# A change to a kernel

A Trainium2 kernel in Tile for eight cores. Each change is traced through the code before it is run; then its result is given, and at the end why.

## The inputs

From the reference program:

~~~python
kernel_name = 'mk_seq_preln_d1_jaxref_r8_eccf03'
~~~

The reference program's inputs, by name, type and shape, before any split over the cores:

~~~text
L0_attn_hidden_states: bfloat16 [1, 1024, 512]
L0_attn_qkv_w: bfloat16 [12288, 512]
L0_attn_out_w: bfloat16 [512, 4096]
L0_attn_gate_w: bfloat16 [4096, 512]
L0_attn_norm_w: bfloat16 [4096]
L0_ffn_W_gate: bfloat16 [512, 8]
L0_ffn_b_gate: bfloat16 [8]
L0_ffn_W_e: bfloat16 [8, 512, 512]
L0_ffn_b_e: bfloat16 [8, 512]
~~~

## The kernel

This version passes the check below.

~~~python
import numpy as np
import ml_dtypes
from concourse import mybir
import concourse.bass as bass
F32 = mybir.dt.float32
BF16 = mybir.dt.bfloat16
F16 = mybir.dt.float16
ACT = mybir.ActivationFunctionType
OP = mybir.AluOpType
ENG = mybir.EngineType
GROUPS = [list(range(8))]
AX = ("core_a", "core_b", "hbm")
H = 4
C = 128
NCH = 8
EPS = 1e-5
PF = 528
def input_shard_spec():
    return {
        "L0_attn_qkv_w": (AX, None),
        "L0_attn_out_w": (None, AX),
        "L0_attn_gate_w": (AX, None),
        "L0_attn_norm_w": (AX,),
    }
def _tables():
    heads = 32
    base = 1.0 / 2.0 ** (8.0 / heads)
    factor = 1.0 - 1 / (32 - 1 + 1e-05) + 1e-05
    slope = (base ** (np.arange(heads) + 1.0)) * factor
    i = np.arange(C)
    diff = i[None, :] - i[:, None]
    mask = np.where(diff[None] >= 0, np.exp(-slope[:, None, None] * np.maximum(diff, 0)[None]), 0.0)
    kdec = np.exp(-slope[:, None] * (C - 1 - i)[None])
    qdec = np.exp(-slope[:, None] * (i + 1)[None])
    bd = np.exp(-slope * C)
    tab = np.zeros((8, 128, H * C + 8), np.float32)
    qd = np.zeros((8, 128, H * C), np.float32)
    for r in range(8):
        hs = slice(r * H, r * H + H)
        tab[r, :, : H * C] = mask[hs].transpose(1, 0, 2).reshape(128, H * C)
        tab[r, :, H * C : H * C + H] = kdec[hs].T
        tab[r, :, H * C + H :] = bd[hs][None]
        qd[r] = qdec[hs].reshape(1, H * C)
    p = np.arange(128)
    selr = np.zeros((128, 2, 2, 16), np.float32)
    for c in range(2):
        selr[:, c, c, :] = p[:, None] % 16 == np.arange(16)[None]
    selr = selr.reshape(128, 2, 32)
    same = (p[:, None] % 32 == np.arange(32)[None]).astype(np.float32)
    cb = np.concatenate(
        [np.eye(128, dtype=np.float32), selr.reshape(128, 64), np.tile(selr, (1, 1, 4)).reshape(128, 256), same], 1)
    avg = 0.25 * (p[:, None] % 32 == p[None] % 32)
    m8 = 0.5 * (np.arange(8)[None] % 4 == (p // 32)[:, None])
    cf = np.concatenate([avg, m8, -avg], 1).astype(np.float32)
    return tab, qd.astype(ml_dtypes.bfloat16), cb.astype(ml_dtypes.bfloat16), cf, np.eye(128).astype(np.float16)
def kernel(tc, ins, outs):
    nc = tc.nc
    x = ins["L0_attn_hidden_states"]
    qkv_w, out_w = ins["L0_attn_qkv_w"], ins["L0_attn_out_w"]
    gate_w, norm_w = ins["L0_attn_gate_w"], ins["L0_attn_norm_w"]
    w_gate, b_gate = ins["L0_ffn_W_gate"], ins["L0_ffn_b_gate"]
    w_e, b_e = ins["L0_ffn_W_e"], ins["L0_ffn_b_e"]
    out = outs[0]
    tab_np, qd_np, cb_np, cf_np, i16_np = _tables()
    tab_d = nc.inline_tensor(tab_np, name="dectab")
    qd_d = nc.inline_tensor(qd_np, name="qdectab")
    cb_d = nc.inline_tensor(cb_np, name="cbtab")
    cf_d = nc.inline_tensor(cf_np, name="cftab")
    i16_d = nc.inline_tensor(i16_np, name="i16tab")
    with (
        tc.sbuf_pool(name="const", bufs=1) as cp,
        tc.sbuf_pool(name="work", bufs=2) as wp,
        tc.psum_pool(name="pp", bufs=2) as pp,
        tc.psum_pool(name="pa", bufs=1) as pa,
    ):
        cb = cp.tile([128, 480], BF16, name="cb")
        ident = cb[:, 0:128]
        selr = cb[:, 128:192].rearrange("p (c m) -> p c m", c=2)
        selr4 = cb[:, 192:448].rearrange("p (c m) -> p c m", c=2)
        same = cb[:, 448:480]
        cf = cp.tile([128, 264], F32, name="cf")
        avg, m8, navg = cf[:, 0:128], cf[:, 128:136], cf[:, 136:264]
        id16 = cp.tile([128, 128], F16, name="id16")
        xr = x[0].rearrange("(q c p) d -> q p c d", p=128, c=2)
        xt = [cp.tile([128, 2, 512], BF16, name=f"xt{q}") for q in range(4)]
        wn = [cp.tile([128, H, 512], BF16, name=f"wn{t}") for t in range(4)]
        own = cp.tile([128, 4, 512], BF16, name="own")
        qkv_r = qkv_w[:, :].rearrange("(h t d) k -> t d h k", t=3, d=128)
        nc.sync.dma_start(out=xt[0][:, 0, :], in_=xr[0][:, 0, :])
        nc.scalar.dma_start(out=xt[0][:, 1, :], in_=xr[0][:, 1, :])
        nc.sync.dma_start(out=cb[:], in_=cb_d[:, :])
        nc.scalar.dma_start(out=wn[1][:, 0:2, :], in_=qkv_r[1][:, 0:2, :])
        nc.sync.dma_start(out=wn[1][:, 2:4, :], in_=qkv_r[1][:, 2:4, :])
        nc.scalar.dma_start(out=id16[:], in_=i16_d[:, :])
        nc.sync.dma_start(out=wn[0][:], in_=qkv_r[0])
        nc.scalar.dma_start(out=wn[2][:], in_=qkv_r[2])
        nc.sync.dma_start(out=wn[3][:], in_=gate_w[:, :].rearrange("(h d) k -> d h k", d=128))
        nc.sync.dma_start(out=xt[1][:], in_=xr[1])
        pid = nc.sync.partition_id()
        tab = cp.tile([128, H * C + 8], F32, name="tab")
        nc.sync.dma_start(out=tab[:], in_=tab_d[bass.ds(pid, 1), :, :].rearrange("r p f -> (r p) f"))
        nw = cp.tile([128, H], BF16, name="nw")
        with nc.allow_non_contiguous_dma(reason="512 norm weights"):
            nc.sync.dma_start(out=nw[:], in_=norm_w[:].rearrange("(h d) -> d h", d=128))
        nc.sync.dma_start(out=own[:], in_=out_w[:, :].rearrange("(b n) e -> n b e", n=128))
        qdt = cp.tile([128, H * C], BF16, name="qdt")
        nc.sync.dma_start(out=qdt[:], in_=qd_d[bass.ds(pid, 1), :, :].rearrange("r p f -> (r p) f"))
        for q in (2, 3):
            nc.sync.dma_start(out=xt[q][:], in_=xr[q])
        nc.sync.dma_start(out=cf[:], in_=cf_d[:, :])
        wg = cp.tile([128, 4, 8], BF16, name="wg")
        with nc.allow_non_contiguous_dma(reason="router weights"):
            nc.sync.dma_start(out=wg[:], in_=w_gate[:, :].rearrange("(k p) e -> p k e", p=128))
        bg = cp.tile([1, 8], BF16, name="bg")
        nc.sync.dma_start(out=bg[:], in_=b_gate[:].rearrange("(o e) -> o e", o=1))
        be = cp.tile([1, 8 * 512], BF16, name="be")
        nc.sync.dma_start(out=be[:], in_=b_e[:, :].rearrange("(o e) h -> o (e h)", o=1))
        xown = cp.tile([128, 4, 128], BF16, name="xown")
        xo = x[0].rearrange("(q c s t) (j f) -> s c j t q f", q=4, c=2, s=8, t=16, j=4)
        for j in range(4):
            for c in range(2):
                nc.sync.dma_start(
                    out=xown[j * 32 + c * 16 : j * 32 + c * 16 + 16, :, :],
                    in_=xo[bass.ds(pid, 1), c, j, :, :, :].rearrange("s t q f -> (s t) q f"),
                )
        we = []
        for e in range(8):
            t = cp.tile([128, 4, 512], BF16, name=f"we{e}")
            nc.sync.dma_start(out=t[:], in_=w_e[e].rearrange("(k p) h -> p k h", p=128))
            we.append(t)
        ones = cp.tile([128, 512], BF16, name="ones")
        nc.vector.memset(ones[:], 1.0)
        mhalf = cp.tile([128, 1], F32, name="mhalf")
        nc.vector.memset(mhalf[:], -0.5)
        eps2 = cp.tile([128, 2], F32, name="eps2")
        nc.vector.memset(eps2[:, 0:1], 0.0)
        nc.vector.memset(eps2[:, 1:2], EPS)
        warm = cp.tile([128, 8], F32, name="warm")
        nc.scalar.activation(warm[:], ones[:, 0:8], ACT.Silu)
        wT = [cp.tile([128, 4, 512], BF16, name=f"wT{t}") for t in range(4)]
        owT = cp.tile([128, H, 512], BF16, name="owT")
        xnT = [cp.tile([128, 4, 256], F16, name=f"xnT{q}") for q in range(4)]
        qT, kT, gt, vv = {}, {}, {}, {}
        part = [cp.tile([128, 2, PF], BF16, name=f"part{q}") for q in range(4)]
        recv = [cp.tile([128, 2, PF], BF16, name=f"recv{q}") for q in range(4)]
        gath = [cp.tile([32, 8, 512], BF16, name=f"gath{q}") for q in range(4)]
        for q in range(4):
            nc.gpsimd.memset(part[q][:, :, 512:PF], 0.0)
        nws = cp.tile([128, H], F32, name="nws")
        flip = [0]
        def evac(dst, src):
            flip[0] ^= 1
            if flip[0]:
                nc.vector.tensor_copy(dst, src)
            else:
                nc.scalar.copy(dst, src)
        def pow_rsqrt(dst):
            nc.gpsimd.tensor_tensor(dst, dst, mhalf[:], OP.pow)
        lnt = {}
        def keep_warm(n):
            ps = pa.tile([128, 512], F32, name="po")
            for _ in range(n):
                nc.tensor.matmul(ps[:], lhsT=ones[:, 0:128], rhs=ones[:], start=True, stop=True)
        def ln_a(q, c):
            st = wp.tile([128, 6], F32, name="st")
            mv = wp.tile([128, 2], F32, name=f"mv{c}")
            rs = wp.tile([128, 1], F32, name=f"rs{c}")
            nc.vector.bn_stats(st[:], xt[q][:, c, :])
            nc.vector.bn_aggr(mv[:], st[:])
            nc.vector.tensor_scalar(rs[:], mv[:, 1:2], EPS, None, OP.add)
            pow_rsqrt(rs[:])
            lnt[q, c] = mv, rs
        def ln_b(q, c):
            mv, rs = lnt[q, c]
            xn = wp.tile([128, 512], F16, name=f"xn{c}")
            nc.vector.tensor_scalar(xn[:], xt[q][:, c, :], mv[:, 0:1], rs[:], OP.subtract, OP.mult)
            lnt[q, c] = xn
        def tr_x(q, c, pool=pp, tag="proj"):
            ps = pool.tile([128, 4, 128], F16, name=tag)
            for k in range(4):
                nc.tensor.transpose(ps[:, k, :], lnt[q, c][:, k * 128 : (k + 1) * 128], id16[:])
            nc.vector.tensor_copy(xnT[q][:, :, c * 128 : (c + 1) * 128], ps[:])
        def tr_w(t, k0, pool, tag, eng):
            ps = pool.tile([128, 2, 512], BF16, name=tag)
            for h in range(H):
                for k in range(2):
                    nc.tensor.transpose(
                        ps[:, k, h * 128 : (h + 1) * 128],
                        wn[t][:, h, (k0 + k) * 128 : (k0 + k + 1) * 128], ident)
            if eng:
                nc.scalar.copy(wT[t][:, k0 : k0 + 2, :], ps[:])
            else:
                nc.vector.tensor_copy(wT[t][:, k0 : k0 + 2, :], ps[:])
        def tr_o(h0):
            ps = pp.tile([128, 2, 512], BF16, name="proj")
            for h in range(2):
                for b in range(4):
                    nc.tensor.transpose(
                        ps[:, h, b * 128 : (b + 1) * 128],
                        own[:, b, (h0 + h) * 128 : (h0 + h + 1) * 128], ident)
            nc.vector.tensor_copy(owT[:, h0 : h0 + 2, :], ps[:])
        def proj_t(q, t, i):
            ps = pp.tile([128, 2, 256], F32, name="proj")
            for h in range(2):
                for k in range(4):
                    nc.tensor.matmul(
                        ps[:, h, :], lhsT=wT[t][:, k, (2 * i + h) * 128 : (2 * i + h + 1) * 128],
                        rhs=xnT[q][:, k, :], start=(k == 0), stop=(k == 3))
            if t == 3:
                g = gt[q, i] = wp.tile([128, 2, 256], F32, name=f"gt{i}")
                nc.scalar.activation(g[:], ps[:], ACT.Tanh, scale=0.5)
                for h in range(2):
                    nc.gpsimd.tensor_scalar(g[:, h, :], g[:, h, :], 1.0, nws[:, 2 * i + h : 2 * i + h + 1], OP.add, OP.mult)
            else:
                d = (qT, kT)[t]
                if i == 0:
                    d[q] = wp.tile([128, H, 256], BF16, name=f"qk{t}")
                nc.scalar.activation(d[q][:, 2 * i : 2 * i + 2, :], ps[:], ACT.Silu)
        def proj_v(q, c):
            ps = pp.tile([128, 512], F32, name="proj")
            for k in range(4):
                nc.tensor.matmul(ps[:], lhsT=xnT[q][:, k, c * 128 : (c + 1) * 128],
                                 rhs=wT[2][:, k, :], start=(k == 0), stop=(k == 3))
            vv[q, c] = wp.tile([128, 512], BF16, name=f"vv{c}")
            nc.scalar.activation(vv[q, c][:], ps[:], ACT.Silu)
        kvs = {}
        T = {}
        mask = tab[:, 0 : H * C]
        def s1(c):
            q, o = c // 2, (c % 2) * 128
            sc = pa.tile([128, H, 128], F32, name="sc")
            for h in range(H):
                nc.tensor.matmul(sc[:, h, :], lhsT=kT[q][:, h, o : o + 128], rhs=qT[q][:, h, o : o + 128],
                                 start=True, stop=True)
            scT = wp.tile([128, H, 128], BF16, name="scT")
            nc.vector.tensor_tensor(scT[:].rearrange("p h i -> p (h i)"), sc[:].rearrange("p h i -> p (h i)"), mask, OP.mult)
            T["sc", c] = scT
            if c > 0:
                qd = wp.tile([128, H, 128], BF16, name="qd")
                nc.gpsimd.tensor_tensor(qd[:], qT[q][:, :, o : o + 128], qdt[:].rearrange("p (h i) -> p h i", h=H), OP.mult)
                T["qd", c] = qd
            if c < NCH - 1:
                kt = pa.tile([128, H, 128], BF16, name="kt")
                for h in range(H):
                    nc.tensor.transpose(kt[:, h, :], kT[q][:, h, o : o + 128], ident)
                kd = wp.tile([128, H, 128], BF16, name="kd")
                nc.vector.tensor_tensor(
                    kd[:], kt[:], tab[:, H * C : H * C + H].unsqueeze(2).to_broadcast([128, H, 128]), OP.mult)
                T["kd", c] = kd
        def s2(c):
            if c == NCH - 1:
                return
            q = c // 2
            v, kd, old = vv[q, c % 2], T["kd", c], kvs.get(c)
            pk = pa.tile([128, H, 128], F32, name="pk")
            for h in range(H):
                nc.tensor.matmul(pk[:, h, :], lhsT=kd[:, h, :], rhs=v[:, h * 128 : (h + 1) * 128], start=True, stop=True)
            new = wp.tile([128, H, 128], BF16, name="kv", bufs=3)
            if old is None:
                nc.vector.tensor_copy(new[:], pk[:])
            else:
                for h in range(H):
                    nc.vector.scalar_tensor_tensor(
                        new[:, h, :], old[:, h, :], tab[:, H * C + H + h : H * C + H + h + 1], pk[:, h, :],
                        OP.mult, OP.add)
            kvs[c + 1] = new
        def s3(c):
            q, o = c // 2, (c % 2) * 128
            v, scT, old = vv[q, c % 2], T["sc", c], kvs.get(c)
            at = pa.tile([128, H, 128], F32, name="at")
            for h in range(H):
                nc.tensor.matmul(at[:, h, :], lhsT=v[:, h * 128 : (h + 1) * 128], rhs=scT[:, h, :],
                                 start=True, stop=(old is None))
                if old is not None:
                    nc.tensor.matmul(at[:, h, :], lhsT=old[:, h, :], rhs=T["qd", c][:, h, :], start=False, stop=True)
            sq = wp.tile([128, H, 128], BF16, name="sq")
            nc.scalar.activation(sq[:], at[:], ACT.Square)
            g = wp.tile([128, H, 128], BF16, name="g")
            for i in range(2):
                nc.vector.tensor_tensor(g[:, 2 * i : 2 * i + 2, :], gt[q, i][:, :, o : o + 128], at[:, 2 * i : 2 * i + 2, :], OP.mult)
            T["g", c], T["sq", c] = g, sq
        def s4(c):
            q = c // 2
            g, sq = T["g", c], T["sq", c]
            po = pa.tile([128, 512], F32, name="po")
            for h in range(H):
                nc.tensor.matmul(po[:], lhsT=g[:, h, :], rhs=owT[:, h, :], start=(h == 0), stop=(h == H - 1))
            ss = pa.tile([128, 1], F32, name="sm")
            for h in range(H):
                nc.tensor.matmul(ss[:], lhsT=sq[:, h, :], rhs=ones[:, 0:1], start=(h == 0), stop=(h == H - 1))
            p = part[q]
            nc.scalar.copy(p[:, c % 2, 0:512], po[:])
            nc.vector.tensor_copy(p[:, c % 2, 512:513], ss[:])
            nc.vector.tensor_tensor(p[:, c % 2, 513:514], ss[:], p[:, c % 2, 512:513], OP.subtract)
        def send(q):
            with tc.collective(replica_groups=GROUPS, shared_outs=[recv[q][:]], sems=1) as cc:
                inc = cc.remote_dma_broadcast_einops(
                    recv[q][:], part[q][:], remote_sem=cc.sems[0], rearrange="R (S t) c f -> S (R t) c f",
                    sizes={"t": 16})
                cc.wait_inc(cc.sems[0], inc, acquire=[recv[q][:]])
        def m1a(q):
            r = recv[q]
            s2p = pa.tile([128, 1], F32, name="sm")
            for c in range(2):
                for i in range(2):
                    nc.tensor.matmul(s2p[:], lhsT=selr4[:, c, :], rhs=r[:, c, 512 + i : 513 + i],
                                     start=(c + i == 0), stop=(c + i == 2))
            o2 = pa.tile([128, 128], F32, name="pk")
            for c in range(2):
                for j in range(4):
                    nc.tensor.matmul(o2[32 * j : 32 * j + 32, :], lhsT=selr[:, c, :], rhs=r[:, c, j * 128 : (j + 1) * 128],
                                     start=(c == 0), stop=(c == 1), tile_position=(0, 32 * j))
            sv = wp.tile([128, 1], F32, name="sv")
            nc.vector.tensor_scalar(sv[:], s2p[:], 4096.0 * EPS, None, OP.add)
            pow_rsqrt(sv[:])
            T["o2", q], T["sv", q] = o2, sv
        def m1b(q):
            y = wp.tile([128, 128], F32, name="y")
            nc.vector.scalar_tensor_tensor(y[:], T["o2", q][:], T["sv", q][:], xown[:, q, :], OP.mult, OP.add)
            st = wp.tile([128, 6], F32, name="st2")
            nc.vector.bn_stats(st[:], y[:])
            mq = wp.tile([128, 2], F32, name="mq")
            nc.vector.bn_aggr(mq[:], st[:])
            nc.vector.scalar_tensor_tensor(mq[:, 1:2], mq[:, 0:1], mq[:, 0:1], mq[:, 1:2], OP.mult, OP.add)
            T["y", q], T["mq", q] = y, mq
        def m2a(q):
            mp = pa.tile([128, 4], F32, name="sm")
            nc.tensor.matmul(mp[:, 0:2], lhsT=avg, rhs=T["mq", q][:], start=True, stop=True)
            nc.tensor.matmul(mp[:, 2:3], lhsT=navg, rhs=T["mq", q][:, 0:1], start=True, stop=True)
            ms = wp.tile([128, 2], F32, name="ms")
            nc.vector.tensor_tensor(ms[:], mp[:, 0:2], eps2[:], OP.add)
            vr = wp.tile([128, 1], F32, name="vr")
            nc.vector.scalar_tensor_tensor(vr[:], mp[:, 2:3], ms[:, 0:1], ms[:, 1:2], OP.mult, OP.add)
            pow_rsqrt(vr[:])
            T["ms", q], T["vr", q] = ms, vr
        def m2b(q):
            yn = wp.tile([128, 128], F16, name="yn")
            nc.vector.tensor_scalar(yn[:], T["y", q][:], T["ms", q][:, 0:1], T["vr", q][:], OP.subtract, OP.mult)
            T["yn", q] = yn
        def m3(q):
            pt = pa.tile([128, 128], F16, name="kt")
            nc.tensor.transpose(pt[:], T["yn", q][:], id16[:])
            ynT = wp.tile([128, 4, 32], F16, name="ynT")
            nc.vector.tensor_copy(ynT[:].rearrange("p j t -> p (j t)"), pt[:])
            yr = wp.tile([128, 4, 4, 32], F16, name="yr")
            nc.gpsimd.tensor_copy(yr[:], ynT[:].unsqueeze(2).to_broadcast([128, 4, 4, 32]))
            T["ynT", q], T["yr", q] = ynT, yr
        def m4z(q, g):
            z = pp.tile([128, 512], F32, name="proj")
            for i in range(4):
                e = 4 * g + i
                nc.tensor.matmul(z[32 * i : 32 * i + 32, :], lhsT=ones[0:1, 0:32], rhs=be[:, e * 512 : (e + 1) * 512],
                                 start=True, stop=False, tile_position=(0, 32 * i))
            T["z", q, g] = z
        def m4(q, g):
            ynT, z = T["ynT", q], T["z", q, g]
            for k in range(4):
                for i in range(4):
                    nc.tensor.matmul(z[32 * i : 32 * i + 32, :], lhsT=ynT[:, k, :], rhs=we[4 * g + i][:, k, :],
                                     start=False, stop=(k == 3), tile_position=(0, 32 * i))
            r = wp.tile([128, 512], BF16, name=f"r{g}")
            nc.scalar.activation(r[:], z[:], ACT.Relu)
            T["r", q, g] = r
        def m5(q):
            lg = pa.tile([128, 8], F32, name="sm")
            nc.tensor.matmul(lg[:], lhsT=ones[0:1, 0:128], rhs=bg[:], start=True, stop=False)
            yr = T["yr", q]
            for k in range(4):
                nc.tensor.matmul(lg[:], lhsT=yr[:, k, :, :].rearrange("p r t -> p (r t)"), rhs=wg[:, k, :],
                                 start=False, stop=(k == 3))
            top = wp.tile([128, 8], F32, name="top")
            nc.vector.max(top[:], lg[:])
            ew = wp.tile([128, 8], F32, name="ew")
            nc.vector.scalar_tensor_tensor(ew[:], lg[:], top[:, 1:2], m8, OP.is_ge, OP.mult)
            w2 = wp.tile([128, 2], F32, name="w2")
            nc.vector.reduce_sum(w2[:], ew[:].rearrange("p (g e) -> p g e", g=2), axis=mybir.AxisListType.X)
            selw = wp.tile([128, 2, 32], BF16, name="selw")
            for g in range(2):
                nc.vector.tensor_scalar(selw[:, g, :], same, w2[:, g : g + 1], None, OP.mult)
            T["selw", q] = selw
        def m6(q):
            selw = T["selw", q]
            mo = pa.tile([128, 128], F32, name="po")
            for g in range(2):
                for j in range(4):
                    nc.tensor.matmul(mo[32 * j : 32 * j + 32, :], lhsT=selw[:, g, :], rhs=T["r", q, g][:, j * 128 : (j + 1) * 128],
                                     start=(g == 0), stop=(g == 1), tile_position=(0, 32 * j))
            yo = wp.tile([128, 128], BF16, name="yo")
            nc.vector.tensor_tensor(yo[:], mo[:], T["y", q][:], OP.add)
            with tc.collective(replica_groups=GROUPS, shared_outs=[gath[q][:]], sems=1) as cc:
                inc = cc.remote_dma_broadcast_einops(
                    gath[q][:], yo[:], remote_sem=cc.sems[0], repeat="R (j p) f -> S p R (j f)", sizes={"p": 32})
                cc.wait_inc(cc.sems[0], inc, acquire=[gath[q][:]])
            o_r = out[0].rearrange("(q c r t) d -> q c t r d", q=4, c=2, r=8)
            for c in range(2):
                (nc.sync, nc.scalar)[c].dma_start(out=o_r[q, c], in_=gath[q][c * 16 : (c + 1) * 16, :, :])
        with tc.manual_schedule(engines={ENG.PE, ENG.Activation, ENG.DVE}):
            keep_warm(10)
            ln_a(0, 0)
            ln_a(0, 1)
            tr_w(1, 0, pp, "proj", 1)
            ln_b(0, 0)
            tr_w(1, 2, pp, "proj", 1)
            tr_x(0, 0, pa, "kt")
            ln_b(0, 1)
            tr_w(0, 0, pa, "sc", 1)
            tr_x(0, 1, pa, "at")
            tr_w(0, 2, pa, "pk", 0)
            proj_t(0, 1, 0)
            proj_t(0, 1, 1)
            tr_w(2, 0, pa, "sc", 0)
            proj_t(0, 0, 0)
            tr_w(2, 2, pa, "pk", 0)
            proj_t(0, 0, 1)
            nc.vector.tensor_scalar(nws[:], nw[:], 0.5 * 64.0, None, OP.mult)
            tr_w(3, 0, pa, "at", 0)
            proj_v(0, 0)
            tr_w(3, 2, pa, "kt", 0)
            proj_v(0, 1)
            ln_a(1, 0)
            ln_a(1, 1)
            s1(0)
            proj_t(0, 3, 0)
            ln_b(1, 0)
            ln_b(1, 1)
            proj_t(0, 3, 1)
            tr_x(1, 0)
            tr_x(1, 1)
            s1(1)
            tr_o(0)
            s2(0)
            s3(0)
            proj_t(1, 1, 0)
            s2(1)
            s3(1)
            tr_o(2)
            proj_t(1, 1, 1)
            s4(0)
            ln_a(2, 0)
            ln_a(2, 1)
            proj_t(1, 0, 0)
            s4(1)
            send(0)
            ln_b(2, 0)
            ln_b(2, 1)
            proj_t(1, 0, 1)
            proj_v(1, 0)
            tr_x(2, 0)
            tr_x(2, 1)
            proj_v(1, 1)
            for q in (1, 2):
                a, b, n, p = 2 * q, 2 * q + 1, q + 1, q - 1
                s1(a)
                proj_t(q, 3, 0)
                m1a(p)
                proj_t(q, 3, 1)
                s1(b)
                m1b(p)
                proj_t(n, 1, 0)
                s2(a)
                m2a(p)
                s3(a)
                m2b(p)
                proj_t(n, 1, 1)
                s2(b)
                s3(b)
                m3(p)
                proj_t(n, 0, 0)
                s4(a)
                m4z(p, 0)
                m4(p, 0)
                if q == 1:
                    ln_a(3, 0)
                    ln_a(3, 1)
                s4(b)
                send(q)
                m5(p)
                proj_t(n, 0, 1)
                if q == 1:
                    ln_b(3, 0)
                    ln_b(3, 1)
                m4z(p, 1)
                m4(p, 1)
                proj_v(n, 0)
                m6(p)
                if q == 1:
                    tr_x(3, 0)
                    tr_x(3, 1)
                proj_v(n, 1)
            q, a, b, p = 3, 6, 7, 2
            s1(a)
            proj_t(q, 3, 0)
            s2(a)
            proj_t(q, 3, 1)
            s1(b)
            s3(a)
            m1a(p)
            s3(b)
            m1b(p)
            s4(a)
            m2a(p)
            s4(b)
            send(q)
            m2b(p)
            m3(p)
            m4z(p, 0)
            m4(p, 0)
            m5(p)
            m4z(p, 1)
            m4(p, 1)
            m6(p)
            p = 3
            m1a(p)
            m1b(p)
            m4z(p, 0)
            m4z(p, 1)
            m2a(p)
            m2b(p)
            keep_warm(6)
            m3(p)
            m4(p, 0)
            m5(p)
            m4(p, 1)
            m6(p)
~~~

## The check

Each version is built for the chip and then run in the instruction-level simulator with its race detector on. The run must end, and the outputs must be finite and agree with the reference within bounds. A version can fail by a data race, a semaphore race, a deadlock, NaN or inf, wrong values, a read of memory that it has not written, or a refusal by the build. The simulator fills memory that was never written with NaN and refuses most reads of bytes that still belong to an earlier tile. Tile gives a tile its slot at its first write; tiles of one tag take their slots in the order in which the code first writes them, while other ready work may be reordered; a deadlock over slots is found when the kernel is built.

## Change 1, to the kernel above

~~~diff
--- before.py
+++ after.py
@@ -52,7 +52,7 @@
     avg = 0.25 * (p[:, None] % 32 == p[None] % 32)
     m8 = 0.5 * (np.arange(8)[None] % 4 == (p // 32)[:, None])
     cf = np.concatenate([avg, m8, -avg], 1).astype(np.float32)
-    return tab, qd.astype(ml_dtypes.bfloat16), cb.astype(ml_dtypes.bfloat16), cf, np.eye(128).astype(np.float16)
+    return tab, qd.astype(ml_dtypes.bfloat16), cb.astype(ml_dtypes.bfloat16), cf
 def kernel(tc, ins, outs):
     nc = tc.nc
     x = ins["L0_attn_hidden_states"]
@@ -61,12 +61,11 @@
     w_gate, b_gate = ins["L0_ffn_W_gate"], ins["L0_ffn_b_gate"]
     w_e, b_e = ins["L0_ffn_W_e"], ins["L0_ffn_b_e"]
     out = outs[0]
-    tab_np, qd_np, cb_np, cf_np, i16_np = _tables()
+    tab_np, qd_np, cb_np, cf_np = _tables()
     tab_d = nc.inline_tensor(tab_np, name="dectab")
     qd_d = nc.inline_tensor(qd_np, name="qdectab")
     cb_d = nc.inline_tensor(cb_np, name="cbtab")
     cf_d = nc.inline_tensor(cf_np, name="cftab")
-    i16_d = nc.inline_tensor(i16_np, name="i16tab")
     with (
         tc.sbuf_pool(name="const", bufs=1) as cp,
         tc.sbuf_pool(name="work", bufs=2) as wp,
@@ -86,14 +85,14 @@
         wn = [cp.tile([128, H, 512], BF16, name=f"wn{t}") for t in range(4)]
         own = cp.tile([128, 4, 512], BF16, name="own")
         qkv_r = qkv_w[:, :].rearrange("(h t d) k -> t d h k", t=3, d=128)
+        nc.scalar.dma_start(out=cb[:, 0:128], in_=cb_d[:, 0:128])
         nc.sync.dma_start(out=xt[0][:, 0, :], in_=xr[0][:, 0, :])
+        nc.sync.dma_start(out=wn[1][:, 0:2, :], in_=qkv_r[1][:, 0:2, :])
         nc.scalar.dma_start(out=xt[0][:, 1, :], in_=xr[0][:, 1, :])
-        nc.sync.dma_start(out=cb[:], in_=cb_d[:, :])
-        nc.scalar.dma_start(out=wn[1][:, 0:2, :], in_=qkv_r[1][:, 0:2, :])
-        nc.sync.dma_start(out=wn[1][:, 2:4, :], in_=qkv_r[1][:, 2:4, :])
-        nc.scalar.dma_start(out=id16[:], in_=i16_d[:, :])
-        nc.sync.dma_start(out=wn[0][:], in_=qkv_r[0])
-        nc.scalar.dma_start(out=wn[2][:], in_=qkv_r[2])
+        nc.scalar.dma_start(out=wn[1][:, 2:4, :], in_=qkv_r[1][:, 2:4, :])
+        nc.sync.dma_start(out=wn[0][:, 0:2, :], in_=qkv_r[0][:, 0:2, :])
+        nc.sync.dma_start(out=wn[0][:, 2:4, :], in_=qkv_r[0][:, 2:4, :])
+        nc.sync.dma_start(out=wn[2][:], in_=qkv_r[2])
         nc.sync.dma_start(out=wn[3][:], in_=gate_w[:, :].rearrange("(h d) k -> d h k", d=128))
         nc.sync.dma_start(out=xt[1][:], in_=xr[1])
         pid = nc.sync.partition_id()
@@ -108,6 +107,7 @@
         for q in (2, 3):
             nc.sync.dma_start(out=xt[q][:], in_=xr[q])
         nc.sync.dma_start(out=cf[:], in_=cf_d[:, :])
+        nc.sync.dma_start(out=cb[:, 128:480], in_=cb_d[:, 128:480])
         wg = cp.tile([128, 4, 8], BF16, name="wg")
         with nc.allow_non_contiguous_dma(reason="router weights"):
             nc.sync.dma_start(out=wg[:], in_=w_gate[:, :].rearrange("(k p) e -> p k e", p=128))
@@ -135,10 +135,11 @@
         eps2 = cp.tile([128, 2], F32, name="eps2")
         nc.vector.memset(eps2[:, 0:1], 0.0)
         nc.vector.memset(eps2[:, 1:2], EPS)
+        nc.vector.tensor_copy(id16[:], ident)
         warm = cp.tile([128, 8], F32, name="warm")
         nc.scalar.activation(warm[:], ones[:, 0:8], ACT.Silu)
         wT = [cp.tile([128, 4, 512], BF16, name=f"wT{t}") for t in range(4)]
-        owT = cp.tile([128, H, 512], BF16, name="owT")
+        owT = cp.tile([128, H, 512], F16, name="owT")
         xnT = [cp.tile([128, 4, 256], F16, name=f"xnT{q}") for q in range(4)]
         qT, kT, gt, vv = {}, {}, {}, {}
         part = [cp.tile([128, 2, PF], BF16, name=f"part{q}") for q in range(4)]
@@ -180,17 +181,18 @@
             for k in range(4):
                 nc.tensor.transpose(ps[:, k, :], lnt[q, c][:, k * 128 : (k + 1) * 128], id16[:])
             nc.vector.tensor_copy(xnT[q][:, :, c * 128 : (c + 1) * 128], ps[:])
-        def tr_w(t, k0, pool, tag, eng):
-            ps = pool.tile([128, 2, 512], BF16, name=tag)
-            for h in range(H):
-                for k in range(2):
+        def tr_w(t, i, pool, tag, eng):
+            ps = pool.tile([128, 4, 256], BF16, name=tag)
+            for h in range(2):
+                for k in range(4):
                     nc.tensor.transpose(
                         ps[:, k, h * 128 : (h + 1) * 128],
-                        wn[t][:, h, (k0 + k) * 128 : (k0 + k + 1) * 128], ident)
+                        wn[t][:, 2 * i + h, k * 128 : (k + 1) * 128], ident)
+            dst = wT[t][:, :, i * 256 : (i + 1) * 256]
             if eng:
-                nc.scalar.copy(wT[t][:, k0 : k0 + 2, :], ps[:])
+                nc.scalar.copy(dst, ps[:])
             else:
-                nc.vector.tensor_copy(wT[t][:, k0 : k0 + 2, :], ps[:])
+                nc.vector.tensor_copy(dst, ps[:])
         def tr_o(h0):
             ps = pp.tile([128, 2, 512], BF16, name="proj")
             for h in range(2):
@@ -198,7 +200,8 @@
                     nc.tensor.transpose(
                         ps[:, h, b * 128 : (b + 1) * 128],
                         own[:, b, (h0 + h) * 128 : (h0 + h + 1) * 128], ident)
-            nc.vector.tensor_copy(owT[:, h0 : h0 + 2, :], ps[:])
+            for h in range(2):
+                nc.vector.tensor_scalar(owT[:, h0 + h, :], ps[:, h, :], nws[:, h0 + h : h0 + h + 1], None, OP.mult)
         def proj_t(q, t, i):
             ps = pp.tile([128, 2, 256], F32, name="proj")
             for h in range(2):
@@ -207,10 +210,9 @@
                         ps[:, h, :], lhsT=wT[t][:, k, (2 * i + h) * 128 : (2 * i + h + 1) * 128],
                         rhs=xnT[q][:, k, :], start=(k == 0), stop=(k == 3))
             if t == 3:
-                g = gt[q, i] = wp.tile([128, 2, 256], F32, name=f"gt{i}")
-                nc.scalar.activation(g[:], ps[:], ACT.Tanh, scale=0.5)
-                for h in range(2):
-                    nc.gpsimd.tensor_scalar(g[:, h, :], g[:, h, :], 1.0, nws[:, 2 * i + h : 2 * i + h + 1], OP.add, OP.mult)
+                if i == 0:
+                    gt[q] = wp.tile([128, H, 256], F32, name="gt")
+                nc.scalar.activation(gt[q][:, 2 * i : 2 * i + 2, :], ps[:], ACT.Tanh, scale=0.5)
             else:
                 d = (qT, kT)[t]
                 if i == 0:
@@ -223,6 +225,12 @@
                                  rhs=wT[2][:, k, :], start=(k == 0), stop=(k == 3))
             vv[q, c] = wp.tile([128, 512], BF16, name=f"vv{c}")
             nc.scalar.activation(vv[q, c][:], ps[:], ACT.Silu)
+            if 2 * q + c < NCH - 1:
+                vd = wp.tile([128, H, 128], BF16, name="vd")
+                nc.gpsimd.tensor_tensor(
+                    vd[:], vv[q, c][:].rearrange("p (h d) -> p h d", h=H),
+                    tab[:, H * C : H * C + H].unsqueeze(2).to_broadcast([128, H, 128]), OP.mult)
+                T["vd", 2 * q + c] = vd
         kvs = {}
         T = {}
         mask = tab[:, 0 : H * C]
@@ -244,26 +252,26 @@
                 for h in range(H):
                     nc.tensor.transpose(kt[:, h, :], kT[q][:, h, o : o + 128], ident)
                 kd = wp.tile([128, H, 128], BF16, name="kd")
-                nc.vector.tensor_tensor(
-                    kd[:], kt[:], tab[:, H * C : H * C + H].unsqueeze(2).to_broadcast([128, H, 128]), OP.mult)
+                nc.scalar.copy(kd[:], kt[:])
                 T["kd", c] = kd
         def s2(c):
             if c == NCH - 1:
                 return
-            q = c // 2
-            v, kd, old = vv[q, c % 2], T["kd", c], kvs.get(c)
+            vd, kd = T["vd", c], T["kd", c]
             pk = pa.tile([128, H, 128], F32, name="pk")
             for h in range(H):
-                nc.tensor.matmul(pk[:, h, :], lhsT=kd[:, h, :], rhs=v[:, h * 128 : (h + 1) * 128], start=True, stop=True)
+                nc.tensor.matmul(pk[:, h, :], lhsT=kd[:, h, :], rhs=vd[:, h, :], start=True, stop=True)
             new = wp.tile([128, H, 128], BF16, name="kv", bufs=3)
-            if old is None:
+            if c == 0:
                 nc.vector.tensor_copy(new[:], pk[:])
             else:
-                for h in range(H):
-                    nc.vector.scalar_tensor_tensor(
-                        new[:, h, :], old[:, h, :], tab[:, H * C + H + h : H * C + H + h + 1], pk[:, h, :],
-                        OP.mult, OP.add)
+                nc.vector.tensor_tensor(new[:], pk[:], T["od", c][:], OP.add)
             kvs[c + 1] = new
+            if c + 1 < NCH - 1:
+                od = wp.tile([128, H, 128], F32, name="od")
+                nc.gpsimd.tensor_tensor(
+                    od[:], new[:], tab[:, H * C + H : H * C + 2 * H].unsqueeze(2).to_broadcast([128, H, 128]), OP.mult)
+                T["od", c + 1] = od
         def s3(c):
             q, o = c // 2, (c % 2) * 128
             v, scT, old = vv[q, c % 2], T["sc", c], kvs.get(c)
@@ -276,8 +284,7 @@
             sq = wp.tile([128, H, 128], BF16, name="sq")
             nc.scalar.activation(sq[:], at[:], ACT.Square)
             g = wp.tile([128, H, 128], BF16, name="g")
-            for i in range(2):
-                nc.vector.tensor_tensor(g[:, 2 * i : 2 * i + 2, :], gt[q, i][:, :, o : o + 128], at[:, 2 * i : 2 * i + 2, :], OP.mult)
+            nc.vector.scalar_tensor_tensor(g[:], gt[q][:, :, o : o + 128], 1.0, at[:], OP.add, OP.mult)
             T["g", c], T["sq", c] = g, sq
         def s4(c):
             q = c // 2
@@ -293,11 +300,10 @@
             nc.vector.tensor_copy(p[:, c % 2, 512:513], ss[:])
             nc.vector.tensor_tensor(p[:, c % 2, 513:514], ss[:], p[:, c % 2, 512:513], OP.subtract)
         def send(q):
-            with tc.collective(replica_groups=GROUPS, shared_outs=[recv[q][:]], sems=1) as cc:
-                inc = cc.remote_dma_broadcast_einops(
-                    recv[q][:], part[q][:], remote_sem=cc.sems[0], rearrange="R (S t) c f -> S (R t) c f",
-                    sizes={"t": 16})
-                cc.wait_inc(cc.sems[0], inc, acquire=[recv[q][:]])
+            inc = cc.remote_dma_broadcast_einops(
+                recv[q][:], part[q][:], remote_sem=cc.sems[q], rearrange="R (S t) c f -> S (R t) c f",
+                sizes={"t": 16})
+            cc.wait_inc(cc.sems[q], inc, acquire=[recv[q][:]])
         def m1a(q):
             r = recv[q]
             s2p = pa.tile([128, 1], F32, name="sm")
@@ -342,9 +348,7 @@
             nc.tensor.transpose(pt[:], T["yn", q][:], id16[:])
             ynT = wp.tile([128, 4, 32], F16, name="ynT")
             nc.vector.tensor_copy(ynT[:].rearrange("p j t -> p (j t)"), pt[:])
-            yr = wp.tile([128, 4, 4, 32], F16, name="yr")
-            nc.gpsimd.tensor_copy(yr[:], ynT[:].unsqueeze(2).to_broadcast([128, 4, 4, 32]))
-            T["ynT", q], T["yr", q] = ynT, yr
+            T["ynT", q] = ynT
         def m4z(q, g):
             z = pp.tile([128, 512], F32, name="proj")
             for i in range(4):
@@ -364,9 +368,9 @@
         def m5(q):
             lg = pa.tile([128, 8], F32, name="sm")
             nc.tensor.matmul(lg[:], lhsT=ones[0:1, 0:128], rhs=bg[:], start=True, stop=False)
-            yr = T["yr", q]
+            ynT = T["ynT", q]
             for k in range(4):
-                nc.tensor.matmul(lg[:], lhsT=yr[:, k, :, :].rearrange("p r t -> p (r t)"), rhs=wg[:, k, :],
+                nc.tensor.matmul(lg[:], lhsT=ynT[:, k, :].unsqueeze(1).to_broadcast([128, 4, 32]), rhs=wg[:, k, :],
                                  start=False, stop=(k == 3))
             top = wp.tile([128, 8], F32, name="top")
             nc.vector.max(top[:], lg[:])
@@ -387,138 +391,112 @@
                                      start=(g == 0), stop=(g == 1), tile_position=(0, 32 * j))
             yo = wp.tile([128, 128], BF16, name="yo")
             nc.vector.tensor_tensor(yo[:], mo[:], T["y", q][:], OP.add)
-            with tc.collective(replica_groups=GROUPS, shared_outs=[gath[q][:]], sems=1) as cc:
-                inc = cc.remote_dma_broadcast_einops(
-                    gath[q][:], yo[:], remote_sem=cc.sems[0], repeat="R (j p) f -> S p R (j f)", sizes={"p": 32})
-                cc.wait_inc(cc.sems[0], inc, acquire=[gath[q][:]])
+            inc = cc.remote_dma_broadcast_einops(
+                gath[q][:], yo[:], remote_sem=cc.sems[4 + q], repeat="R (j p) f -> S p R (j f)", sizes={"p": 32})
+            cc.wait_inc(cc.sems[4 + q], inc, acquire=[gath[q][:]])
             o_r = out[0].rearrange("(q c r t) d -> q c t r d", q=4, c=2, r=8)
             for c in range(2):
                 (nc.sync, nc.scalar)[c].dma_start(out=o_r[q, c], in_=gath[q][c * 16 : (c + 1) * 16, :, :])
-        with tc.manual_schedule(engines={ENG.PE, ENG.Activation, ENG.DVE}):
-            keep_warm(10)
+        def m4f(q):
+            m4z(q, 0)
+            m4(q, 0)
+            m4z(q, 1)
+            m4(q, 1)
+        with (
+            tc.collective(replica_groups=GROUPS, shared_outs=[t[:] for t in recv + gath], sems=8) as cc,
+            tc.manual_schedule(engines={ENG.PE, ENG.Activation, ENG.DVE}),
+        ):
+            keep_warm(6)
             ln_a(0, 0)
             ln_a(0, 1)
             tr_w(1, 0, pp, "proj", 1)
             ln_b(0, 0)
-            tr_w(1, 2, pp, "proj", 1)
+            tr_w(1, 1, pp, "proj", 1)
             tr_x(0, 0, pa, "kt")
             ln_b(0, 1)
             tr_w(0, 0, pa, "sc", 1)
             tr_x(0, 1, pa, "at")
-            tr_w(0, 2, pa, "pk", 0)
             proj_t(0, 1, 0)
+            tr_w(0, 1, pa, "pk", 0)
             proj_t(0, 1, 1)
             tr_w(2, 0, pa, "sc", 0)
             proj_t(0, 0, 0)
-            tr_w(2, 2, pa, "pk", 0)
+            tr_w(2, 1, pa, "pk", 0)
             proj_t(0, 0, 1)
             nc.vector.tensor_scalar(nws[:], nw[:], 0.5 * 64.0, None, OP.mult)
             tr_w(3, 0, pa, "at", 0)
             proj_v(0, 0)
-            tr_w(3, 2, pa, "kt", 0)
-            proj_v(0, 1)
+            tr_w(3, 1, pa, "po", 0)
             ln_a(1, 0)
             ln_a(1, 1)
-            s1(0)
-            proj_t(0, 3, 0)
-            ln_b(1, 0)
-            ln_b(1, 1)
-            proj_t(0, 3, 1)
-            tr_x(1, 0)
-            tr_x(1, 1)
-            s1(1)
-            tr_o(0)
-            s2(0)
-            s3(0)
-            proj_t(1, 1, 0)
-            s2(1)
-            s3(1)
-            tr_o(2)
-            proj_t(1, 1, 1)
-            s4(0)
-            ln_a(2, 0)
-            ln_a(2, 1)
-            proj_t(1, 0, 0)
-            s4(1)
-            send(0)
-            ln_b(2, 0)
-            ln_b(2, 1)
-            proj_t(1, 0, 1)
-            proj_v(1, 0)
-            tr_x(2, 0)
-            tr_x(2, 1)
-            proj_v(1, 1)
-            for q in (1, 2):
+            for q in range(4):
                 a, b, n, p = 2 * q, 2 * q + 1, q + 1, q - 1
                 s1(a)
+                if q == 0:
+                    tr_o(0)
+                if q < 3:
+                    proj_v(q, 1)
+                if q > 0:
+                    m1a(p)
+                s2(a)
+                s1(b)
+                if q < 3:
+                    ln_b(n, 0)
+                    ln_b(n, 1)
                 proj_t(q, 3, 0)
-                m1a(p)
+                if q == 0:
+                    tr_o(2)
+                if q > 0:
+                    m1b(p)
                 proj_t(q, 3, 1)
-                s1(b)
-                m1b(p)
-                proj_t(n, 1, 0)
-                s2(a)
-                m2a(p)
+                s2(b)
+                if q > 0:
+                    m2a(p)
                 s3(a)
-                m2b(p)
-                proj_t(n, 1, 1)
-                s2(b)
+                if q < 3:
+                    tr_x(n, 0)
+                    tr_x(n, 1)
+                    proj_t(n, 1, 0)
+                else:
+                    proj_v(q, 1)
                 s3(b)
-                m3(p)
-                proj_t(n, 0, 0)
+                if q > 0:
+                    m2b(p)
                 s4(a)
-                m4z(p, 0)
-                m4(p, 0)
-                if q == 1:
-                    ln_a(3, 0)
-                    ln_a(3, 1)
+                if q > 0:
+                    m3(p)
+                if q < 3:
+                    proj_t(n, 1, 1)
                 s4(b)
                 send(q)
-                m5(p)
-                proj_t(n, 0, 1)
+                if q < 2:
+                    ln_a(q + 2, 0)
+                    ln_a(q + 2, 1)
+                if q < 3:
+                    proj_t(n, 0, 0)
+                    proj_t(n, 0, 1)
+                    proj_v(n, 0)
                 if q == 1:
-                    ln_b(3, 0)
-                    ln_b(3, 1)
-                m4z(p, 1)
-                m4(p, 1)
-                proj_v(n, 0)
-                m6(p)
-                if q == 1:
-                    tr_x(3, 0)
-                    tr_x(3, 1)
-                proj_v(n, 1)
-            q, a, b, p = 3, 6, 7, 2
-            s1(a)
-            proj_t(q, 3, 0)
-            s2(a)
-            proj_t(q, 3, 1)
-            s1(b)
-            s3(a)
-            m1a(p)
-            s3(b)
-            m1b(p)
-            s4(a)
-            m2a(p)
-            s4(b)
-            send(q)
-            m2b(p)
-            m3(p)
-            m4z(p, 0)
-            m4(p, 0)
-            m5(p)
-            m4z(p, 1)
-            m4(p, 1)
-            m6(p)
-            p = 3
-            m1a(p)
-            m1b(p)
-            m4z(p, 0)
-            m4z(p, 1)
-            m2a(p)
-            m2b(p)
-            keep_warm(6)
-            m3(p)
-            m4(p, 0)
-            m5(p)
-            m4(p, 1)
-            m6(p)
+                    m4f(0)
+                    m5(0)
+                    m6(0)
+            m4f(1)
+            m5(1)
+            m1a(3)
+            m6(1)
+            m4z(2, 0)
+            m4(2, 0)
+            m1b(3)
+            m2a(3)
+            m4z(2, 1)
+            m4(2, 1)
+            m5(2)
+            m2b(3)
+            m6(2)
+            m4z(3, 0)
+            m4z(3, 1)
+            m3(3)
+            m4(3, 0)
+            m5(3)
+            m4(3, 1)
+            m6(3)
~~~

### Trace

1. The diff, hunk by hunk.
- `_tables` and `i16_d`: the fp16 identity table goes. `id16` is now written by `nc.vector.tensor_copy(id16[:], ident)`.
- Loads: `cb` splits into 0:128 (scalar queue, first) and 128:480 (later). `wn[0]` and `wn[1]` are split by heads, and queues change.
- `owT` becomes F16, and `tr_o` scales by `nws`. The gate tile is `gt[q]`, [128, 4, 256] F32.
- `tr_w` goes by head pairs, into a [128, 4, 256] BF16 bank.
- `proj_v` adds `vd` (gpsimd). `kd` is a plain ScalarE copy. `s2` uses `vd` and a new `od` (gpsimd).
- `s3` computes `(gt + 1) * at` in one op.
- `send` and `m6` share one collective with 8 semaphores. `yr` goes, and `m5` broadcasts `ynT`.
- The schedule is rewritten as `for q in range(4)`. Tags touched: `pk`, `kt`, `sc`, `at`, `po`, `sm`, `proj`.

2. Does `id16` hold its data before `tr_x`? `cb[:, 0:128]` is loaded by the first scalar DMA, `ident` is exactly that slice, and the copy is written after it. The tile dependency orders DMA, copy and transpose. The values 0 and 1 convert exactly from bf16. `selr`, `selr4` and `same` lie in columns 128:480, whose load is written before the schedule that calls `m1a` and `m5`. All of `cb` is written.

3. `tr_w(t, i, ...)`: for i = 0, h is 0 and 1 and k is 0 to 3. `ps[:, k, h*128...]` takes `wn[t][:, 2i+h, k*128...]`, and the destination is `wT[t][:, :, 0:256]`. For i = 1 the destination is 256:512. One tile takes 4*256*2 = 2048 bytes, one bank. `proj_t(0, 1, 0)` reads columns 0:256, written by `tr_w(1, 0)`. `proj_t(0, 0, 1)` reads 256:512 after `tr_w(0, 1)`. `proj_v(0, 0)` comes after both halves of `wT[2]`. Each read is covered.

4. Is `nws` written before `tr_o`? `nc.vector.tensor_scalar(nws[:], nw[:], ...)` stands before the loop and `tr_o(0)` inside it. The partition of `owT[:, h]` is the index d inside head h, which is the index of `nws[:, h]`. Moving the scale from the gate to the weight leaves the product equal, and `sq` never contained it. `1.0` is now added in `s3`, whose op has one PSUM tensor (`at`) and one SBUF tensor (`gt`). The algebra holds.

5. Decay: `pk` = sum over p of `kd[p] * vd[p]`, with the position factor moved from k to v, so it is the same product. `od(c+1)` = `new * bd` from `tab` columns 516:520, four values. `s2(1)` reads `T["od", 1]` made by `s2(0)`. `s2(6)` reads `od` 6 made by `s2(5)`, since 6 < 7. GpSimd reads only SBUF here (`vv`, `new`, `tab`), as the Trainium skill's PSUM page requires. `vd` has two slots: `vd(2)` is written at the end of trip 0, after `s2(0)` and `s2(1)`. `kv` has three slots: `kv(4)`, written in `s2(3)`, takes the slot of `kv(1)`, whose last reads are in trip 0. No fault here.

6. `m5`: `ynT[:, k, :].unsqueeze(1).to_broadcast([128, 4, 32])` gives 128 columns in the order (r, t), the same order as the former `yr` copy. The partition remains dim 0 and the repeat is a free-dimension step of 0. Equal contents.

7. PSUM slots in the new order. Pool `pa` has `bufs=1`, so a new tile of a tag waits for the last reader of the earlier one. `sc`, `kt`, `at`, `po` and `sm` are each read inside the function that writes them. For `sm`: `ss` in `s4`, `s2p` in `m1a`, `mp` in `m2a` and `lg` in `m5` all have their readers beside them. `proj` has two slots: `m4z(3, 0)` and `m4z(3, 1)` hold both until `m4`, and nothing else takes `proj` between.

8. In the loop, `pk` has two kinds of user. In `s2`: `pk = pa.tile([128, H, 128], F32, name="pk")`, read by the DVE op that makes `new`. In `m1a`: `o2 = pa.tile([128, 128], F32, name="pk")`, which is not read in `m1a`. Its reader is in `m1b`: `scalar_tensor_tensor(y[:], T["o2", q][:], ...)`. Does any `s2` stand between `m1a` and `m1b`?

Trip q = 0: `m1a` is skipped, and `s2(0)` and `s2(1)` each release `pk` themselves.

Trip q = 1, p = 0: `s1(2)`, `proj_v(1, 1)`, `m1a(0)`, `s2(2)`, `s1(3)`, `ln_b(2, 0)`, `ln_b(2, 1)`, `proj_t(1, 3, 0)`, `m1b(0)`. So `s2(2)` stands between them. Its c is 2, so the early return for c = 7 does not apply.

9. Following it: after `m1a(0)` the one `pk` slot holds `o2(0)`. The first `pk` matmul of `s2(2)` on PE waits until the read of `o2(0)` by `y` on DVE is done. On DVE the written order is `s2(2)`'s `tensor_tensor(new[:], pk[:], T["od", 2][:], OP.add)`, then work of `s1(3)` and `ln_b`, then `y` of `m1b(0)`. The `new` op needs PE's `pk` matmuls. So PE waits for DVE's `y`, which is behind `new`, which waits for PE.

10. Can the order be loosened? `tc.manual_schedule(engines={ENG.PE, ENG.Activation, ENG.DVE})` covers both engines, so the written order of each stands. A free scheduler could have lifted `y` ahead of `new`, but DVE is in the set. The slot order cannot swap either: tiles of one tag are first written in code order, `o2(0)` before `pk` of `s2(2)`. The former order placed `m1b(p)` before `s2(a)`, so the cycle is new. Trips q = 2 (`s2(4)`) and q = 3 (`s2(6)`) repeat it. In the tail, `m1a(3)` to `m1b(3)` holds no `s2`.

11. Collective: `cc.sems[q]` serves send q and `cc.sems[4 + q]` serves gather q, indices 0 to 7 of 8, each with one increment and one wait. No semaphore is shared between transfers. How the builder treats one collective around the whole schedule is not in the printed lines.

12. Weighing: the arithmetic, operands and initial writes close. The one fault found is the cycle on the single `pk` slot at `m1a(0)`, `s2(2)`, `m1b(0)`. It depends on no timing and holds in each trip with q > 0. A deadlock over slots is found when the kernel is built, so it should be met before any simulated value. The forecast is a deadlock.

Verdict before the run: it deadlocks (chance of passing: 4 in 100).

### Result

The version was refused by the build.

~~~text
AssertionError: matmul: the stationary operand (lhsT) lowers to [[128, 128], [0, 4], [1, 32]], which must be a [K, M] pattern with exactly one free dimension (got 3 dims including the partition dim); slice or rearrange lhsT so its free dims merge (the compiler back end: "RHS AP can only have one free dimension")
~~~

## Trying a fix

The message names the stationary operand of a matmul: [[128, 128], [0, 4], [1, 32]] is 128 partitions at row step 128, then four repeats at step 0 of 32 adjacent elements. That is `ynT[:, k, :].unsqueeze(1).to_broadcast([128, 4, 32])` in `m5`, which replaced the packed `yr`. Steps 0 and 1 cannot merge, so two free dims remain where one is allowed. A repair must give all four 32-row groups of `lg` the same logits from a flat `ynT[:, k, :]`. Four column tiles, as in `m4z` and `m4`, do so without bringing back the GpSimd copy. Steps 8 to 10 found a second fault that this refusal hid: `s2(a)` takes `pk` between `m1a(p)` and `m1b(p)`; with these two put together, no `s2` stands between.

~~~diff
--- before.py
+++ after.py
@@ -368,9 +368,12 @@
         def m5(q):
             lg = pa.tile([128, 8], F32, name="sm")
-            nc.tensor.matmul(lg[:], lhsT=ones[0:1, 0:128], rhs=bg[:], start=True, stop=False)
+            for j in range(4):
+                nc.tensor.matmul(lg[32 * j : 32 * j + 32, :], lhsT=ones[0:1, 0:32], rhs=bg[:],
+                                 start=True, stop=False, tile_position=(0, 32 * j))
             ynT = T["ynT", q]
             for k in range(4):
-                nc.tensor.matmul(lg[:], lhsT=ynT[:, k, :].unsqueeze(1).to_broadcast([128, 4, 32]), rhs=wg[:, k, :],
-                                 start=False, stop=(k == 3))
+                for j in range(4):
+                    nc.tensor.matmul(lg[32 * j : 32 * j + 32, :], lhsT=ynT[:, k, :], rhs=wg[:, k, :],
+                                     start=False, stop=(k == 3), tile_position=(0, 32 * j))
             top = wp.tile([128, 8], F32, name="top")
             nc.vector.max(top[:], lg[:])
@@ -437,6 +440,4 @@
                 if q < 3:
                     proj_v(q, 1)
-                if q > 0:
-                    m1a(p)
                 s2(a)
                 s1(b)
@@ -448,4 +449,5 @@
                     tr_o(2)
                 if q > 0:
+                    m1a(p)
                     m1b(p)
                 proj_t(q, 3, 1)
~~~

Each `lhsT` in `m5` now has one free dim of 32, and each quadrant of `lg` opens its own group with the bias and adds four k terms in the former order. With `m1a(p)` beside `m1b(p)`, `o2` takes `pk` after `s2(a)` has released it and frees it before `s2(b)`. The other tags show no reader behind a later tile. The open risk is the single collective around the whole schedule with eight semaphores; a pass is likelier than not. Chance of passing: 80 in 100.

The patched version passed the check.

The run confirms that the build accepts the patched version and that its outputs agree; it was not run on a chip. The patch cures the operand fault and keeps the GpSimd copy out. It gives up issuing `m1a(p)` ahead of `s2(a)`, and `m5` now writes 20 matmuls for 5. Moving `m1a(p)` was not tested alone. "A repair must" is too strong: the packed `yr` would also do.

## Why change 1 failed

The rule, which the message states, is that a matmul's stationary operand has exactly one free dimension. Two dimensions with counts above 1 merge only if the outer step equals the inner step times the inner count; a repeat in front of a run with a nonzero step never meets that. The `yr` copy protected these lines: its repeats lay in memory, so they merged into 128 columns. The cycle on the `pk` slot follows from the printed order, but no run shows it.

On a chip. The build refuses this version, so no program exists and nothing reaches a chip.

The trace in hindsight. Step 6 stopped short: what it says is true, and it misses the fault. It closes with "The partition remains dim 0 and the repeat is a free-dimension step of 0. Equal contents." It checked which values would be read, not whether the stationary operand may have two free dimensions. The removed `.rearrange("p r t -> p (r t)")` was the printed sign.

Steps 8 to 10 describe a cycle that the printed order supports, but the build stopped at the operand, so it was not run. Step 12's "the arithmetic, operands and initial writes close" is false for operands, and it took the slot cycle for the first fault to be met without considering that an operand is refused when the matmul is written.

Two smaller slips change nothing. Step 7 says that `po` is read inside the function that writes it, but `keep_warm` writes one that nothing reads. Step 10's "The former order placed `m1b(p)` before `s2(a)`" holds for q = 1 and 2; for q = 3 the former order had `s2(a)` before `m1a(p)`, which has no cycle either.

To carry over. When a materialised repeat is replaced by a `to_broadcast` inside a matmul's lhsT, write out the [step, count] pairs: a step of 0 with a count above 1 in front of another free dimension cannot merge, and the builder takes only one free dimension there.
